# A change to a kernel

A Trainium2 kernel in raw Bass. Each change is traced through the code before it is run; then its result is given, and at the end why.

## The inputs

From the reference program:

~~~python
kernel_name = 'mk_recurrent_d1_jaxref_r2_96d178'
~~~

The reference program's inputs, by name, type and shape:

~~~text
L0_attn_x: float32 [8, 1024, 512]
L0_attn_local_qkv_w: float32 [512, 384]
L0_attn_sparse_qkv_w: float32 [512, 384]
L0_attn_memory_bank: float32 [64, 128]
L0_attn_memory_proj_w: float32 [512, 128]
L0_attn_mem_out_w: float32 [256, 128]
L0_attn_mem_out_b: float32 [128]
L0_attn_pred_in_w: float32 [512, 128]
L0_attn_pred_in_b: float32 [128]
L0_attn_pred1_w: float32 [128, 256]
L0_attn_pred1_b: float32 [256]
L0_attn_pred2_w: float32 [256, 128]
L0_attn_pred2_b: float32 [128]
L0_attn_warboss_w: float32 [512, 512]
L0_attn_warboss_b: float32 [512]
L0_ffn_w1: float32 [512, 2048]
L0_ffn_b1: float32 [2048]
L0_ffn_w2: float32 [2048, 512]
L0_ffn_b2: float32 [512]
~~~

## The kernel

This version passes the check below. Parts that the changes do not touch are left out, as marked.

~~~python
from contextlib import ExitStack
import concourse.bass as bass
from concourse import mybir
F32 = mybir.dt.float32
F32R = mybir.dt.float32r
I32 = mybir.dt.int32
ALU = mybir.AluOpType
ACT = mybir.ActivationFunctionType
AX_X = mybir.AxisListType.X
P = 128
B, S, D = 8, 1024, 512
HD, MEM = 128, 64
WIDTH = 2048
KT = D // P
HALF = 512
TILES = S // P
HTILES = HALF // P
CH = WIDTH // P
TOPK = max(1, int(S * 0.1))
ROUNDS = (TOPK + 7) // 8
ROUNDS_S = (TOPK // 2 + 7) // 8
SCALE = HD ** -0.5
EPS = 1e-5
LOWEST, HIGHEST = -3.0e38, 3.0e38
RSQRT_SEED = float(0x5F3759DF)
NEWTON = 3
LO_ROW = 32
MP, PI, QL, QS, KL, KS, VL, VS = range(8)
JOBS = ["mp", "pi", "ql", "ms", "p1a", "p1b", "qs", "wt", "kl", "ret", "p2", "ks",
        "mo", "tr0", "tr1", "tr2", "tr3", "v01", "v23"]
NJ = len(JOBS)
BANKS = 8
U_KS, U_KL, U_VL, U_VS = 0, 2, 4, 6
T_QL, T_QS, T_MEM, T_PRED = range(4)
def wait_alone(eng, sem, value, passed):
    eng.wait_ge(sem, value)
    eng.sem_inc(passed, 1)
def product(nc, out, w_hi, w_lo, x_hi, x_lo, first, last):
    nc.tensor.matmul(out, w_hi, x_hi, start=first, stop=False)
    nc.tensor.matmul(out, w_hi, x_lo, start=False, stop=False)
    return nc.tensor.matmul(out, w_lo, x_hi, start=False, stop=last)
def build(nc, x, w, out):
    xnT_d = nc.dram_tensor("xnT_scratch", [2 * B, P, KT, HALF], F32)
    kv_d = nc.dram_tensor("kv_scratch", [B, P, 8, HALF], F32)
    tile_d = nc.dram_tensor("tile_scratch", [B * TILES, P, 4, P], F32)
    with ExitStack() as outer:
        def sb(name, shape, dt):
            return outer.enter_context(nc.sbuf_tensor(name, shape, dt))
        ident = sb("ident", [P, P], F32)
        ww_hi = sb("ww_hi", [P, KT, D], F32R)
        ww_lo = sb("ww_lo", [P, KT, D], F32R)
        rows = sb("rows", [P, D], F32R)
        pick = sb("pick", [P, 2, P], F32R)
        w2 = sb("w2", [P, CH, D], F32)
        b1 = sb("b1", [P, CH], F32)
        stage1(nc, x, w, xnT_d, kv_d, tile_d, ident, ww_hi, ww_lo, rows, pick, w2, b1)
        stage2(nc, x, w, xnT_d, kv_d, tile_d, ident, ww_hi, ww_lo, rows, pick, w2, b1, out)
def stage1(nc, x, w, xnT_d, kv_d, tile_d, ident, ww_hi, ww_lo, rows, pick, w2, b1):
    XP, PIN, WT, RET = range(4)
    LO = ["xp", "pin", "wt", "gelu", "ret"]
    KV_SLOT = {"ks": 0, "kl": 1}
    PER = 2 * NJ
    SM_LOADS = 9
    CONSTS = 7
    WK_LOADS = 4
    with ExitStack() as ctx:
        def sb(name, shape, dt):
            return ctx.enter_context(nc.sbuf_tensor(name, shape, dt))
        def sem(name):
            return ctx.enter_context(nc.semaphore(name))
        wp_hi = sb("wp_hi", [P, KT, 8 * P], F32R)
        wp_lo = sb("wp_lo", [P, KT, 8 * P], F32R)
        staged = w2[:, :, :].rearrange("p c n -> p (c n)")
        wp = staged[:, 0:KT * 8 * P].rearrange("p (k n) -> p k n", k=KT)
        ww = staged[:, KT * 8 * P:KT * 8 * P + KT * D].rearrange("p (k n) -> p k n", k=KT)
        sm = sb("sm", [P, 7, P], F32)
        sm_hi = sb("sm_hi", [P, 7, P], F32R)
        sm_lo = sb("sm_lo", [P, 7, P], F32R)
        bkT = sb("bkT", [P, MEM], F32)
        bkT_s = sb("bkT_s", [P, 2, MEM], F32R)
        pick32 = sb("pick32", [P, 2, P], F32)
        rows32 = sb("rows32", [P, D], F32)
        b_pi = sb("b_pi", [P, 1], F32)
        b_p1 = sb("b_p1", [P, 2], F32)
        b_p2 = sb("b_p2", [P, 1], F32)
        b_mo = sb("b_mo", [P, 1], F32)
        xin = sb("xin1", [P, HTILES, D], F32)
        stats = sb("stats", [P, HTILES, 6], F32)
# ... lines 89 to 95 left out
        xnT_lo = sb("xnT1_lo", [P, 2, KT, HALF], F32R)
        act32 = sb("act32", [P, 2, HALF], F32)
        act_hi = sb("act_hi", [P, 4, HALF], F32R)
        act_lo = sb("act_lo", [P, 4, HALF], F32R)
        gelu = sb("gelu", [P, 2, HALF], F32)
        gelu_hi = sb("gelu_hi", [P, 2, HALF], F32R)
        gelu_lo = sb("gelu_lo", [P, 2, HALF], F32R)
        nmx = sb("nmx", [P, HTILES], F32)
        esum = sb("esum", [P, HTILES], F32)
        mscore = sb("mscore", [P, HTILES, MEM], F32)
        einv = sb("einv", [P, HTILES], F32)
        we = sb("we", [P, HTILES, MEM], F32)
        tiles_out = sb("tiles_out", [P, HTILES, 4, P], F32)
        kv_out = sb("kv_out", [P, 4, HALF], F32)
        ps = ctx.enter_context(nc.psum_tensor("ps1", [P, BANKS, 512], F32))
        w_in = [sem(f"w_in{k}") for k in range(KT)]
        ww_in = sem("ww_in")
        sm_in = sem("sm_in")
        rows_in = sem("rows_in")
        w2_in = sem("w2_in")
        consts = sem("consts")
        w_h = sem("w_h")
        w_split = sem("w_split")
        rows_h = sem("rows_h")
        sm_split = sem("sm_split")
        bkT_ps = sem("bkT_ps")
        bkT_out = sem("bkT_out")
        bkT_split = sem("bkT_split")
        x_in = sem("x_in")
        ln_step = sem("ln_step")
        xn_ready = sem("xn_ready")
# ... lines 127 to 139 left out
        def done(n, name):
            return KT + n * NJ + JOBS.index(name) + 1
        def bank(hh, name):
            return (KT + hh * NJ + JOBS.index(name)) % BANKS
        def bank_free(b, hh, name):
            p = hh * NJ + JOBS.index(name)
            own = [q for q in range(-KT, p) if (q - p) % BANKS == 0]
            if isinstance(b, int):
                return KT + own[-1] + 1 if own else None
            near = max(q for q in range(p - BANKS - PER, p) if
                       (q >= 0 and (q - p) % BANKS == 0) or (q < 0 and (q + PER - p) % BANKS == 0))
            return KT + b * PER + near + 1
        def lo(n, name):
            return n * len(LO) + LO.index(name) + 1
        def first(n):
            return isinstance(n, int) and n == 0
        with nc.Block() as block:
            @block.sync
            def _(sp):
                lq, sq = w["local_qkv_w"], w["sparse_qkv_w"]
                sp.dma_start(xin[:, :, :], x[0, 0:HALF, :].rearrange("(t p) d -> p t d", p=P)).then_inc(x_in, 16)
                for k in range(KT):
                    r = slice(k * P, (k + 1) * P)
                    sp.dma_start(wp[:, k, 0:P], w["memory_proj_w"][r, :]).then_inc(w_in[k], 16)
                    sp.dma_start(wp[:, k, P:2 * P], w["pred_in_w"][r, :]).then_inc(w_in[k], 16)
                    pairs = wp[:, k, 2 * P:8 * P].rearrange("p (i h n) -> p i h n", h=2, n=P)
                    for head, weights in enumerate((lq, sq)):
                        sp.dma_start(pairs[:, :, head, :], weights[r, :].rearrange("p (i n) -> p i n", n=P))\
                            .then_inc(w_in[k], 16)
                sp.dma_start(ww[:, :, :], w["warboss_w"].rearrange("(k p) n -> p k n", p=P)).then_inc(ww_in, 16)
                sp.wait_ge(xn_ready, 1)
                sp.dma_start(xin[:, :, :], x[0, HALF:S, :].rearrange("(t p) d -> p t d", p=P)).then_inc(x_in, 16)
                sp.wait_ge(w_split, 2 * KT)
                sp.dma_start(w2[:, :, :], w["w2"].rearrange("(c p) n -> p c n", p=P)).then_inc(w2_in, 16)
                def steps(b):
                    for hh in range(2):
                        n = 2 * b + hh
                        nb = (b + 1) & (B - 1)
                        wait_alone(sp, xn_ready, n + 2, sp_passed)
                        sp.dma_start(xin[:, :, :],
                                     x[bass.ds(nb, 1), hh * HALF:(hh + 1) * HALF, :]
                                     .rearrange("a (t p) d -> p (a t) d", p=P)).then_inc(x_in, 16)
                        sp.wait_ge(bank_read, KT if first(n) else done(n - 1, "tr3"))
                        sp.dma_start(xnT_d[bass.ds(n, 1), :, :, :].rearrange("a p k n -> p (a k) n"),
                                     xnT[:, :, :]).then_inc(xnT_st, 16)
                        def store_kv(first_slot):
                            own = slice(first_slot, first_slot + 2)
                            sp.dma_start(kv_d[bass.ds(b, 1), :, :, :]
                                         .rearrange("a p (u h) n -> p (a u) h n", h=2)[:, own, hh, :],
                                         kv_out[:, own, :]).then_inc(kv_st, 16)
                        wait_alone(sp, bank_read, done(n, "ks"), sp_passed)
                        store_kv(0)
                        sp.wait_ge(bank_read, done(n, "mo"))
                        sp.dma_start(tile_d[bass.ds(n * HTILES, HTILES), :, :, :].rearrange("t p s n -> p t (s n)"),
                                     tiles_out[:, :, :, :].rearrange("p t s n -> p t (s n)")).then_inc(tiles_st, 16)
                        wait_alone(sp, bank_read, done(n, "v23"), sp_passed)
                        store_kv(2)
                steps(0)
                with sp.Fori(1, B) as b:
                    steps(b)
                sp.wait_ge(xnT_st, 16 * 2 * B)
                sp.wait_ge(kv_st, 16 * 4 * B)
                sp.wait_ge(tiles_st, 16 * 2 * B)
                sp.wait_ge(w2_in, 16)
            @block.gpsimd
            def _(pool):
                pool.memset(rows32[:, :], 0.0).then_inc(consts, 1)
                pool.wait_ge(consts, 1)
                pool.memset(sm[MEM:P, 6, :], 0.0).then_inc(consts, 1)
                pool.wait_ge(consts, 2)
                pool.memset(ident[:, :], 0.0).then_inc(consts, 1)
                pool.wait_ge(consts, 3)
                pool.memset(pick32[:, :, :], 0.0).then_inc(consts, 1)
                pool.wait_ge(consts, 4)
                pool.affine_select(out=ident[:, :], in_=ident[:, :], compare_op=ALU.not_equal, fill=1.0,
                                   base=0, pattern=[[-1, P]], channel_multiplier=1).then_inc(consts, 1)
                for i, row in enumerate((0, LO_ROW)):
                    pool.wait_ge(consts, 5 + i)
                    pool.affine_select(out=pick32[:, :, :], in_=pick32[:, :, :], compare_op=ALU.not_equal, fill=1.0,
                                       base=-row, pattern=[[-1, 2], [0, P]], channel_multiplier=1).then_inc(consts, 1)
                for k in range(2 * KT):
                    pool.wait_ge(w_h, k + 1)
                    lo_, src, hi = ((wp_lo[:, k, :], wp[:, k, :], wp_hi[:, k, :]) if k < KT else
                                    (ww_lo[:, k - KT, :], ww[:, k - KT, :], ww_hi[:, k - KT, :]))
                    pool.tensor_tensor(lo_, src, hi.bitcast(F32), ALU.subtract).then_inc(w_split, 1)
            @block.scalar
            def _(act):
                def column(name):
                    return w[name].rearrange("(p a) -> p a", a=1)
                act.dma_start(sm[:, 0:2, :], w["mem_out_w"].rearrange("(k p) n -> p k n", p=P)).then_inc(sm_in, 16)
                act.dma_start(sm[:, 2:4, :], w["pred1_w"].rearrange("p (k n) -> p k n", k=2)).then_inc(sm_in, 16)
                act.dma_start(sm[:, 4:6, :], w["pred2_w"].rearrange("(k p) n -> p k n", p=P)).then_inc(sm_in, 16)
                act.dma_start(sm[0:MEM, 6, :], w["memory_bank"]).then_inc(sm_in, 16)
                act.dma_start(b_pi[:, :], column("pred_in_b")).then_inc(sm_in, 16)
                act.dma_start(b_p2[:, :], column("pred2_b")).then_inc(sm_in, 16)
                act.dma_start(b_mo[:, :], column("mem_out_b")).then_inc(sm_in, 16)
                with nc.allow_non_contiguous_dma(reason="biases by column"):
                    act.dma_start(b_p1[:, :], w["pred1_b"].rearrange("(k p) -> p k", p=P)).then_inc(sm_in, 16)
                    act.dma_start(b1[:, :], w["b1"].rearrange("(k p) -> p k", p=P)).then_inc(sm_in, 16)
                act.wait_ge(consts, 1)
                for row, bias in ((0, "warboss_b"), (1, "b2"), (LO_ROW, "warboss_b"), (LO_ROW + 1, "b2")):
                    act.dma_start(rows32[row:row + 1, :], w[bias].rearrange("(a n) -> a n", a=1)).then_inc(rows_in, 16)
                for k in range(KT):
                    act.wait_ge(w_in[k], 16 * WK_LOADS)
                    nc.scalar.activation(wp_hi[:, k, :], wp[:, k, :], ACT.Copy).then_inc(w_h, 1)
                act.wait_ge(bkT_ps, 1)
                nc.scalar.activation(bkT[:, :], ps[:, BANKS - 1, 0:MEM], ACT.Copy)
                nc.scalar.activation(bkT_s[:, 0, :], ps[:, BANKS - 1, 0:MEM], ACT.Copy).then_inc(bkT_out, 1)
                act.wait_ge(sm_in, 16 * SM_LOADS)
                for k in range(KT):
                    act.wait_ge(job_done, k + 1)
                    nc.scalar.activation(xnT[:, k, :], ps[:, k, :], ACT.Copy)
                    nc.scalar.activation(xnT_hi[:, 0, k, :], ps[:, k, :], ACT.Copy).then_inc(bank_read, 1)
                act.wait_ge(ww_in, 16)
                for k in range(KT):
                    nc.scalar.activation(ww_hi[:, k, :], ww[:, k, :], ACT.Copy).then_inc(w_h, 1)
                def steps(b):
                    for hh in range(2):
                        n = 2 * b + hh
                        for name in JOBS:
                            src = ps[:, bank(hh, name), :]
                            act.wait_ge(job_done, done(n, name))
                            if name == "mp":
                                nc.scalar.activation(act32[:, XP, :], src, ACT.Copy)
                                last = nc.scalar.activation(act_hi[:, XP, :], src, ACT.Copy)
                            elif name == "pi":
                                nc.scalar.activation(act32[:, PIN, :], src, ACT.Identity, bias=b_pi[:, :])
                                last = nc.scalar.activation(act_hi[:, PIN, :], src, ACT.Identity, bias=b_pi[:, :])
                            elif name == "ret":
                                nc.scalar.activation(act32[:, RET % 2, :], src, ACT.Copy)
                                last = nc.scalar.activation(act_hi[:, RET, :], src, ACT.Copy)
                            elif name == "wt":
                                src = ps[0:MEM, bank(hh, name), :]
                                nc.scalar.activation(act32[0:MEM, WT % 2, :], src, ACT.Copy)
                                last = nc.scalar.activation(act_hi[0:MEM, WT, :], src, ACT.Copy)
                            elif name == "ms":
                                act.wait_ge(max_ready, n + 1)
                                for t in range(HTILES):
                                    last = nc.scalar.activation(we[:, t, :], mscore[:, t, :], ACT.Exp,
                                                                bias=nmx[:, t:t + 1], accum_out=esum[:, t:t + 1])
                            elif name in ("p1a", "p1b"):
                                c = int(name == "p1b")
                                last = nc.scalar.activation(gelu[:, c, :], src, ACT.Gelu, bias=b_p1[:, c:c + 1])
                            elif name in ("ql", "qs", "p2", "mo"):
                                if name == "ql" and not first(n):
                                    act.wait_ge(tiles_st, 16 * n)
                                slot = {"ql": T_QL, "qs": T_QS, "p2": T_PRED, "mo": T_MEM}[name]
                                dst = tiles_out[:, :, slot, :]
                                src = src.rearrange("p (t n) -> p t n", n=P)
                                if name in ("p2", "mo"):
                                    bias = b_p2 if name == "p2" else b_mo
                                    last = nc.scalar.activation(dst, src, ACT.Identity, bias=bias[:, :])
                                else:
                                    last = nc.scalar.activation(dst, src, ACT.Copy)
                            elif name in ("kl", "ks"):
                                if name == "kl" and not first(n):
                                    act.wait_ge(kv_st, 32 * n)
                                last = nc.scalar.activation(kv_out[:, KV_SLOT[name], :], src, ACT.Copy)
                            elif name in ("v01", "v23"):
                                c = 2 * P * int(name == "v23")
                                last = nc.scalar.activation(
                                    kv_out[:, 2:4, c:c + 2 * P].rearrange("p h (t n) -> p t h n", n=P),
                                    src.rearrange("p (t h n) -> p t h n", t=2, h=2), ACT.Copy)
                            else:
                                k = int(name[2])
                                if k == 0:
                                    act.wait_ge(xnT_st, 16 * (n + 1))
                                    act.wait_ge(xlo_ready, KT * (n + 1))
                                nc.scalar.activation(xnT[:, k, :], src, ACT.Copy)
                                last = nc.scalar.activation(xnT_hi[:, 1 - hh, k, :], src, ACT.Copy)
                            last.then_inc(bank_read, 1)
                steps(0)
                with act.Fori(1, B) as b:
                    steps(b)
            @block.vector
            def _(dve):
                def subtract(out, value, hi):
                    return nc.vector.tensor_tensor(out, value, hi.bitcast(F32), ALU.subtract)
                def layer_norm(n):
                    if not first(n):
                        nc.vector.sem_clear(ln_step)
                    dve.wait_ge(x_in, 16 * (n + 1))
                    step = [0]
                    def link(ins):
                        ins.then_inc(ln_step, 1)
                        step[0] = step[0] + 1
                        dve.wait_ge(ln_step, step[0])
                    for t in range(HTILES):
                        last = nc.vector.bn_stats(stats[:, t, :], xin[:, t, :])
                    link(last)
                    for t in range(HTILES):
                        last = nc.vector.bn_aggr(mv[:, t, :], stats[:, t, :])
                    link(last)
                    link(nc.vector.tensor_scalar(var[:, :], mv[:, :, 1], EPS, None, ALU.add))
                    link(nc.vector.tensor_scalar(rstd[:, :].bitcast(I32), var[:, :].bitcast(I32),
                                                 -0.5, RSQRT_SEED, ALU.mult, ALU.add))
                    link(nc.vector.tensor_scalar(var[:, :], var[:, :], -0.5, None, ALU.mult))
                    for _ in range(NEWTON):
                        link(nc.vector.tensor_tensor(nt[:, :], rstd[:, :], rstd[:, :], ALU.mult))
                        link(nc.vector.tensor_tensor(nt[:, :], nt[:, :], var[:, :], ALU.mult))
                        link(nc.vector.scalar_tensor_tensor(out=rstd[:, :], in0=nt[:, :], scalar=1.5, in1=rstd[:, :],
                                                            op0=ALU.add, op1=ALU.mult))
                    for t in range(HTILES):
                        last = nc.vector.tensor_scalar(xn[:, t, :], xin[:, t, :], mv[:, t, 0:1],
                                                       rstd[:, t:t + 1], ALU.subtract, ALU.mult)
                    last.then_inc(xn_ready, 1)
                dve.wait_ge(sm_in, 16 * SM_LOADS)
                dve.wait_ge(consts, CONSTS)
                nc.vector.tensor_copy(sm_hi[:, :, :], sm[:, :, :]).then_inc(sm_split, 1)
                dve.wait_ge(sm_split, 1)
                subtract(sm_lo[:, :, :], sm[:, :, :], sm_hi[:, :, :]).then_inc(sm_split, 1)
                layer_norm(0)
                for k in range(KT):
                    dve.wait_ge(bank_read, k + 1)
                    subtract(xnT_lo[:, 0, k, :], xnT[:, k, :], xnT_hi[:, 0, k, :]).then_inc(xlo_ready, 1)
                dve.wait_ge(bkT_out, 1)
                subtract(bkT_s[:, 1, :], bkT[:, :], bkT_s[:, 0, :]).then_inc(bkT_split, 1)
                dve.wait_ge(rows_in, 16 * 4)
                dve.wait_ge(consts, CONSTS)
                nc.vector.tensor_copy(pick[:, :, :], pick32[:, :, :])
                nc.vector.tensor_copy(rows[:, :], rows32[:, :]).then_inc(rows_h, 1)
                dve.wait_ge(rows_h, 1)
                lo_rows = slice(LO_ROW, 2 * LO_ROW)
                subtract(rows[lo_rows, :], rows32[lo_rows, :], rows[lo_rows, :])
                layer_norm(1)
                def steps(b):
                    for hh in range(2):
                        n = 2 * b + hh
                        for name, slot in (("mp", XP), ("pi", PIN)):
                            dve.wait_ge(bank_read, done(n, name))
                            subtract(act_lo[:, slot, :], act32[:, slot, :], act_hi[:, slot, :]).then_inc(lo_ready, 1)
                        dve.wait_ge(job_done, done(n, "ms"))
                        part = ps[:, bank(hh, "ms"), :].rearrange("p (t i m) -> p t i m", i=2, m=MEM)
                        nc.vector.tensor_copy(mscore[:, :, :], part[:, :, 1, :]).then_inc(ms_step, 1)
                        dve.wait_ge(ms_step, 2 * n + 1)
                        nc.vector.tensor_tensor(mscore[:, :, :], mscore[:, :, :], part[:, :, 0, :], ALU.add)\
                            .then_inc(ms_step, 1)
                        dve.wait_ge(ms_step, 2 * n + 2)
                        nc.vector.tensor_reduce(nmx[:, :], mscore[:, :, :], AX_X, ALU.max,
                                                negate=True).then_inc(max_ready, 1)
                        dve.wait_ge(bank_read, done(n, "ms"))
                        nc.vector.reciprocal(einv[:, :], esum[:, :]).then_inc(inv_ready, 1)
                        dve.wait_ge(inv_ready, n + 1)
                        for t in range(HTILES):
                            last = nc.vector.tensor_scalar(we[:, t, :], we[:, t, :], einv[:, t:t + 1], None, ALU.mult)
                        last.then_inc(wn_ready, 1)
                        dve.wait_ge(bank_read, done(n, "p1b"))
                        nc.vector.tensor_copy(gelu_hi[:, :, :], gelu[:, :, :]).then_inc(ghi_ready, 1)
                        dve.wait_ge(bank_read, done(n, "wt"))
                        subtract(act_lo[0:MEM, WT, :], act32[0:MEM, WT % 2, :], act_hi[0:MEM, WT, :]).then_inc(lo_ready, 1)
                        dve.wait_ge(ghi_ready, n + 1)
                        subtract(gelu_lo[:, :, :], gelu[:, :, :], gelu_hi[:, :, :]).then_inc(lo_ready, 1)
                        dve.wait_ge(bank_read, done(n, "ret"))
                        subtract(act_lo[:, RET, :], act32[:, RET % 2, :], act_hi[:, RET, :]).then_inc(lo_ready, 1)
                        for k in range(KT):
                            dve.wait_ge(bank_read, done(n, f"tr{k}"))
                            subtract(xnT_lo[:, 1 - hh, k, :], xnT[:, k, :], xnT_hi[:, 1 - hh, k, :])\
                                .then_inc(xlo_ready, 1)
                        layer_norm(n + 2)
                steps(0)
                with dve.Fori(1, B) as b:
                    steps(b)
            @block.tensor
            def _(pe):
                pe.wait_ge(sm_in, 16 * SM_LOADS)
                pe.wait_ge(consts, CONSTS)
                nc.tensor.transpose(ps[:, BANKS - 1, 0:MEM], sm[0:MEM, 6, :], ident[0:MEM, 0:MEM]).then_inc(bkT_ps, 1)
                def transposes(k, bk):
                    for t in range(HTILES):
                        last = nc.tensor.transpose(ps[:, bk, t * P:(t + 1) * P], xn[:, t, k * P:(k + 1) * P],
                                                   ident[:, :])
                    return last
                pe.wait_ge(xn_ready, 1)
                for k in range(KT):
                    transposes(k, k).then_inc(job_done, 1)
                pe.wait_ge(w_split, KT)
                pe.wait_ge(sm_split, 2)
                pe.wait_ge(bkT_split, 1)
                def steps(b):
                    for hh in range(2):
                        n = 2 * b + hh
                        pe.wait_ge(xlo_ready, KT * (n + 1))
                        for name in JOBS:
                            bk = bank(hh, name)
                            dst = ps[:, bk, :]
                            free = bank_free(b, hh, name)
                            if free is not None:
                                pe.wait_ge(bank_read, free)
                            columns = {"mp": MP, "pi": PI, "ql": QL, "qs": QS, "kl": KL, "ks": KS}
                            if name in columns:
                                c = slice(columns[name] * P, (columns[name] + 1) * P)
                                for k in range(KT):
                                    last = product(nc, dst, wp_hi[:, k, c], wp_lo[:, k, c], xnT_hi[:, hh, k, :],
                                                   xnT_lo[:, hh, k, :], k == 0, k == KT - 1)
                            elif name == "ms":
                                pe.wait_ge(lo_ready, lo(n, "xp"))
                                for t in range(HTILES):
                                    c = slice(t * P, (t + 1) * P)
                                    nc.tensor.matmul(dst[:, 2 * t * MEM:2 * (t + 1) * MEM], act_hi[:, XP, c],
                                                     bkT_s[:, :, :], start=True, stop=False)
                                    last = nc.tensor.matmul(dst[:, 2 * t * MEM:(2 * t + 1) * MEM], act_lo[:, XP, c],
                                                            bkT_s[:, 0, :], start=False, stop=True)
                            elif name in ("p1a", "p1b"):
                                c = 2 + int(name == "p1b")
                                pe.wait_ge(lo_ready, lo(n, "pin"))
                                last = product(nc, dst, sm_hi[:, c, :], sm_lo[:, c, :], act_hi[:, PIN, :],
                                               act_lo[:, PIN, :], True, True)
                            elif name == "wt":
                                wait_alone(pe, wn_ready, n + 1, pe_passed)
                                for t in range(HTILES):
                                    last = nc.tensor.transpose(ps[0:MEM, bk, t * P:(t + 1) * P], we[:, t, :],
                                                               ident[:, :])
                            elif name == "ret":
                                pe.wait_ge(lo_ready, lo(n, "wt"))
                                last = product(nc, dst, sm_hi[0:MEM, 6, :], sm_lo[0:MEM, 6, :],
                                               act_hi[0:MEM, WT, :], act_lo[0:MEM, WT, :], True, True)
                            elif name == "p2":
                                pe.wait_ge(lo_ready, lo(n, "gelu"))
                                for c in range(2):
                                    last = product(nc, dst, sm_hi[:, 4 + c, :], sm_lo[:, 4 + c, :],
                                                   gelu_hi[:, c, :], gelu_lo[:, c, :], c == 0, c == 1)
                            elif name == "mo":
                                pe.wait_ge(lo_ready, lo(n, "ret"))
                                for c, slot in enumerate((XP, RET)):
                                    last = product(nc, dst, sm_hi[:, c, :], sm_lo[:, c, :], act_hi[:, slot, :],
                                                   act_lo[:, slot, :], c == 0, c == 1)
                            elif name in ("v01", "v23"):
                                v = slice(VL * P, (VS + 1) * P)
                                for tt in range(2):
                                    t = 2 * int(name == "v23") + tt
                                    c = slice(t * P, (t + 1) * P)
                                    for k in range(KT):
                                        last = product(nc, dst[:, tt * 2 * P:(tt + 1) * 2 * P], xnT_hi[:, hh, k, c],
                                                       xnT_lo[:, hh, k, c], wp_hi[:, k, v], wp_lo[:, k, v],
                                                       k == 0, k == KT - 1)
                            else:
                                if name == "tr0":
                                    pe.wait_ge(xn_ready, n + 2)
                                last = transposes(int(name[2]), bk)
                            last.then_inc(job_done, 1)
                steps(0)
                with pe.Fori(1, B) as b:
                    steps(b)
def stage2(nc, x, w, xnT_d, kv_d, tile_d, ident, ww_hi, ww_lo, rows, pick, w2, b1, out):
    HC = CH // HTILES
    BC = 2 * CH
    GAP = 4
    with ExitStack() as ctx:
        def sb(name, shape, dt):
            return ctx.enter_context(nc.sbuf_tensor(name, shape, dt))
        def sem(name):
            return ctx.enter_context(nc.semaphore(name))
# ... lines 492 to 528 left out
        scores = ctx.enter_context(nc.psum_tensor("scores", [P, S], F32))
        hid = ctx.enter_context(nc.psum_tensor("hid", [P, HALF], F32))
        o = ctx.enter_context(nc.psum_tensor("o", [P, D], F32))
        acc = ctx.enter_context(nc.psum_tensor("acc", [P, HTILES, D], F32))
# ... lines 533 to 571 left out
        R_GATES, R_MAX, R_INVERSE = 2, 5, 6
        STEPS = 2 + (2 * ROUNDS - 1) + (2 * ROUNDS_S - 1) + 2
        def known_first(v, least):
            return isinstance(v, int) and v < least
        with nc.Block() as block:
            @block.sync
            def _(sp):
                def load_w1(C, c):
                    if not known_first(C, 2):
                        sp.wait_ge(w1_l, C - 1)
                    sp.dma_start(w1[:, c % 2, :, :], w["w1"].rearrange("(k p) n -> p k n", p=P)
                                 [:, :, (c % CH) * P:(c % CH + 1) * P]).then_inc(w1_in[c % 2], 16)
                def load_kv(b, u, src):
                    before = 8 * b + u - 3
                    if not known_first(before, 1):
                        wait_alone(sp, xn_l, before, sp_passed)
                    sp.dma_start(units[:, u % 4, :], kv_d[bass.ds(src, 1), :, u, :]
                                 .rearrange("a p n -> p (a n)")).then_inc(units_in[u % 4], 16)
                def load_xn(h, k, src):
                    wait_alone(sp, kv_l, 4 * h + k + 1, sp_passed)
                    sp.dma_start(units[:, k, :], xnT_d[bass.ds(src, 1), :, k, :]
                                 .rearrange("a p n -> p (a n)")).then_inc(units_in[k], 16)
                def load_tl(m, src):
                    if not known_first(m, 1):
                        wait_alone(sp, tl_l, m, sp_passed)
                    sp.dma_start(tl[:, :, :], tile_d[bass.ds(src, 1), :, :, :]
                                 .rearrange("a p s n -> p (a s) n")).then_inc(tl_in, 16)
# ... lines 599 to 611 left out
                def load_x(m, b, T):
                    if not known_first(m, 2):
                        wait_alone(sp, fin_ready, m - 1, sp_passed)
                    sp.dma_start(xin[:, T % 2, :], x[bass.ds(b, 1), T * P:(T + 1) * P, :]
                                 .rearrange("a p n -> p (a n)")).then_inc(xr_in[T % 2], 16)
                def store(m, b, T):
                    wait_alone(sp, fin_ready, m + 1, sp_passed)
                    sp.dma_start(out[bass.ds(b, 1), T * P:(T + 1) * P, :].rearrange("a p n -> p (a n)"),
                                 gate[:, T % HTILES, :]).then_inc(out_st[T % HTILES], 16)
# ... lines 621 to 648 left out
                slots(0)
                with sp.Fori(1, B) as b:
                    slots(b)
                for T in range(HTILES, TILES):
# ... lines 653 to 661 left out
            def _(act):
                def hi(out_, src, ready):
                    return nc.scalar.activation(out_, src, ACT.Copy).then_inc(ready, 1)
                def split_w1(C, c):
                    act.wait_ge(w1_in[c % 2], 8 * (C - c % 2) + 16)
                    hi(w1_hi[:, c % 2, :, :], w1[:, c % 2, :, :], w1_h)
                def split_kv(g, u):
                    act.wait_ge(units_in[u % 4], 8 * (g - u % 4) + 16)
                    hi(kv_hi[:, u, :], units[:, u % 4, :], kv_h)
                def split_xn(h, k):
                    act.wait_ge(units_in[k], 32 * h + 32)
                    hi(xnT_hi[:, k, :], units[:, k, :], xn_h)
                def split_tl(m, parity):
                    act.wait_ge(tl_in, 16 * m + 16)
                    hi(tl_hi[:, parity, :, :], tl[:, :, :], tl_h)
                def sparse_scores(m, parity):
                    act.wait_ge(ss_done, m + 1)
                    if not known_first(m, 2):
                        act.wait_ge(masked, m - 1)
                    nc.scalar.activation(sc[:, parity, :], scores[:, :], ACT.Copy, scale=SCALE).then_inc(sc_ready, 1)
                def chunk(C, c, h_next):
                    act.wait_ge(f1_done, C + 1)
                    if not known_first(C, 2):
                        act.wait_ge(h_l, C - 1)
                        act.wait_ge(f2_done, C - 1)
                    bias = b1[:, c % CH:c % CH + 1]
                    nc.scalar.activation(h32[:, c % 2, :], hid[:, :], ACT.Relu, bias=bias)
                    nc.scalar.activation(h_hi[:, c % 2, :], hid[:, :], ACT.Relu, bias=bias).then_inc(h_h, 1)
                    hi(w2_hi[:, c % 2, :], w2[:, c % CH, :], w2_h)
                    if c % CH == CH - 1:
# ... lines 692 to 694 left out
                def transposed(i):
                    act.wait_ge(tr_done, i + 1)
                    for j in range(2):
                        if not known_first(i, 1):
                            act.wait_ge(pT_l, 2 * i - 1 + j)
                        c = slice(j * 512, (j + 1) * 512)
                        nc.scalar.activation(pT[:, j, :], scores[:, c], ACT.Copy)
                        nc.scalar.activation(pT_s[:, j * HTILES:(j + 1) * HTILES, 0, :],
                                             scores[:, c].rearrange("p (t n) -> p t n", n=P), ACT.Copy)\
                            .then_inc(pT_h, 1)
                def head_out(i, head):
                    act.wait_ge(pv_done, i + 1)
                    nc.scalar.activation(at[:, head, :, :], o[:, 0:2 * P].rearrange("p (i n) -> p i n", n=P), ACT.Copy)
                    nc.scalar.activation(at_hi[:, head, :], o[:, 0:P], ACT.Copy).then_inc(at_h, 1)
                def gates(h):
                    for t in range(HTILES):
                        act.wait_ge(ffn_done, HTILES * h + t + 1)
                        if not known_first(h, 1):
                            act.wait_ge(out_st[t], 16 * h)
                        nc.scalar.activation(gate[:, t, :], acc[:, t, :], ACT.Tanh, scale=0.5).then_inc(tanh_ready, 1)
                def mix(m, t):
                    act.wait_ge(mix_done, m + 1)
                    if not known_first(m, HTILES):
                        act.wait_ge(prod_ready, m - HTILES + 1)
                    nc.scalar.activation(mixed[:, t, :], o[:, :], ACT.Copy, scale=0.5).then_inc(mix_ready, 1)
                split_tl(0, 0)
                split_kv(0, U_KS)
# ... lines 722 to 728 left out
                def sparse_probabilities(m):
                    act.wait_ge(invs_ready, m + 1)
                    nc.scalar.activation(prob[:, 1, :], prob[:, 1, :], ACT.Copy, scale=inv[:, 1:2]).then_inc(pr_ready, 1)
                def slots(b):
                    for T in range(TILES):
# ... lines 734 to 786 left out
            def _(pool):
                def lo(out_, value, hi_, ready):
                    return nc.gpsimd.tensor_tensor(out_, value, hi_.bitcast(F32), ALU.subtract).then_inc(ready, 1)
                def split_w1(C, c):
                    pool.wait_ge(w1_h, C + 1)
                    lo(w1_lo[:, c % 2, :, :], w1[:, c % 2, :, :], w1_hi[:, c % 2, :, :], w1_l)
                def split_kv(g, u):
                    pool.wait_ge(kv_h, g + 1)
                    lo(kv_lo[:, u, :], units[:, u % 4, :], kv_hi[:, u, :], kv_l)
                def split_tl(m, parity):
                    pool.wait_ge(tl_h, m + 1)
                    lo(tl_lo[:, parity, :, :], tl[:, :, :], tl_hi[:, parity, :, :], tl_l)
                def chunk(C, c):
                    pool.wait_ge(h_h, C + 1)
                    lo(h_lo[:, c % 2, :], h32[:, c % 2, :], h_hi[:, c % 2, :], h_l)
                    pool.wait_ge(w2_h, C + 1)
                    lo(w2_lo[:, c % 2, :], w2[:, c % CH, :], w2_hi[:, c % 2, :], w2_l)
                    split_w1(C + 2, c + 2)
                def transposed(i):
                    for j in range(2):
                        pool.wait_ge(pT_h, 2 * i + j + 1)
                        half = slice(j * HTILES, (j + 1) * HTILES)
                        lo(pT_s[:, half, 1, :], pT[:, j, :].rearrange("p (t n) -> p t n", n=P), pT_s[:, half, 0, :], pT_l)
                def head_out(i, head):
                    pool.wait_ge(at_h, i + 1)
                    lo(at[:, head, 0, :], at[:, head, 0, :], at_hi[:, head, :], at_left)
                    pool.wait_ge(at_left, i + 1)
                    nc.gpsimd.tensor_tensor(at_lo[:, head, :], at[:, head, 0, :], at[:, head, 1, :], ALU.add)\
                        .then_inc(at_l, 1)
                def residual(m, T):
                    t = T % HTILES
                    pool.wait_ge(gate_ready, m + 1)
                    pool.wait_ge(mix_ready, m + 1)
                    nc.gpsimd.tensor_tensor(gate[:, t, :], gate[:, t, :], mixed[:, t, :], ALU.mult)\
                        .then_inc(prod_ready, 1)
                    pool.wait_ge(prod_ready, m + 1)
                    pool.wait_ge(xr_in[T % 2], 8 * (m - T % 2) + 16)
                    nc.gpsimd.tensor_tensor(gate[:, t, :], gate[:, t, :], xin[:, T % 2, :], ALU.add)\
                        .then_inc(fin_ready, 1)
# ... lines 826 to 872 left out
                def apply_threshold(m, T):
                    dve.wait_ge(step, 1 + STEPS * (T + 1))
                    dve.wait_ge(es_ready, m + 1)
                    nc.vector.scalar_tensor_tensor(out=prob[:, 1, :], in0=sc[:, T % 2, :], scalar=kth[:, :],
                                                   in1=prob[:, 1, :], op0=ALU.is_ge, op1=ALU.mult,
                                                   accum_out=sums[:, 1:2]).then_inc(masked, 1)
                    dve.wait_ge(masked, m + 1)
                    nc.vector.reciprocal(inv[:, 1:2], sums[:, 1:2]).then_inc(invs_ready, 1)
                def gates(h):
                    for t in range(HTILES):
                        dve.wait_ge(tanh_ready, HTILES * h + t + 1)
                        nc.vector.scalar_tensor_tensor(out=gate[:, t, :], in0=gate[:, t, :], scalar=1.0,
                                                       in1=acc[:, t, :], op0=ALU.add, op1=ALU.mult)\
                            .then_inc(gate_ready, 1)
                def full_max(m):
                    dve.wait_ge(sl_done, m + 1)
                    nc.vector.tensor_reduce(mxl[:, :], scores[:, :], AX_X, ALU.max).then_inc(nml_step, 1)
                    dve.wait_ge(nml_step, m + 1)
                    nc.vector.tensor_scalar(nml[:, :], mxl[:, :], -SCALE, None, ALU.mult).then_inc(nml_ready, 1)
                def full_inverse(m):
                    dve.wait_ge(el_ready, m + 1)
                    nc.vector.reciprocal(inv[:, 0:1], sums[:, 0:1]).then_inc(invl_ready, 1)
                def search(m, T, b):
                    done = [1 + STEPS * T]
                    def count(ins):
                        ins.then_inc(step, 1)
                        done[0] += 1
                        return done[0]
# ... lines 901 to 935 left out
                def gates_of_half(m, T, b):
                    if T % HTILES == 0 and not known_first(m, 1):
                        gates(2 * b + T // HTILES - 1)
                def split_xn(h):
                    for k in range(KT):
                        dve.wait_ge(xn_h, KT * h + k + 1)
                        nc.vector.tensor_tensor(xnT_lo[:, k, :], units[:, k, :], xnT_hi[:, k, :].bitcast(F32),
                                                ALU.subtract).then_inc(xn_l, 1)
# ... lines 944 to 963 left out
            def _(pe):
                def f1(C, c, h):
                    pe.wait_ge(w1_l, C + 1)
                    if not known_first(C, 1):
                        pe.wait_ge(h_h, C)
                    for k in range(KT):
                        if c % CH == 0:
                            pe.wait_ge(xn_l, KT * h + k + 1)
                        last = product(nc, hid[:, :], w1_hi[:, c % 2, k, :], w1_lo[:, c % 2, k, :],
                                       xnT_hi[:, k, :], xnT_lo[:, k, :], k == 0, k == KT - 1)
                    last.then_inc(f1_done, 1)
# ... lines 975 to 989 left out
                def head_scores(parity, slot, unit, done):
                    for j in range(2):
                        last = product(nc, scores[:, j * 512:(j + 1) * 512], tl_hi[:, parity, slot, :],
                                       tl_lo[:, parity, slot, :], kv_hi[:, unit + j, :], kv_lo[:, unit + j, :],
                                       True, True)
                    last.then_inc(done, 1)
                def transposes(i, head):
                    pe.wait_ge(pr_ready, i + 1)
                    for j in range(TILES):
                        last = nc.tensor.transpose(scores[:, j * P:(j + 1) * P], prob[:, head, j * P:(j + 1) * P],
                                                   ident[:, :])
                    last.then_inc(tr_done, 1)
# ... lines 1002 to 1012 left out
                def sparse_head_out(m, b_kv):
                    pe.wait_ge(at_h, 2 * m + 1)
                    pe.wait_ge(kv_l, b_kv)
                    head_out(2 * m + 1, U_VS)
                def mix(m, parity):
                    pe.wait_ge(at_l, 2 * m + 2)
                    for j in range(2):
                        product(nc, o[:, :], at_hi[:, j, :], at_lo[:, j, :], ww_hi[:, j, :], ww_lo[:, j, :],
                                j == 0, False)
                    for j in (T_MEM, T_PRED):
                        product(nc, o[:, :], tl_hi[:, parity, j, :], tl_lo[:, parity, j, :], ww_hi[:, j, :],
                                ww_lo[:, j, :], False, False)
                    nc.tensor.matmul(o[:, :], pick[:, 0, :], rows[:, :], start=False, stop=True)\
                        .then_inc(mix_done, 1)
                def sparse_scores(m, parity, kv_count):
                    pe.wait_ge(tl_l, m + 1)
                    if kv_count is not None:
                        pe.wait_ge(kv_l, kv_count)
                    head_scores(parity, T_QS, U_KS, ss_done)
# ... lines 1032 to 1076 left out
def program(nc, ins, out):
    names = {n.removeprefix("L0_attn_").removeprefix("L0_ffn_"): a for n, a in ins.items()}
    build(nc, names["x"], names, out)
_OUT = ((B, S, D), "float32")
_ORDER = ["L0_attn_x", "L0_attn_local_qkv_w", "L0_attn_sparse_qkv_w", "L0_attn_memory_bank",
# ... lines 1082 to 1084 left out
def kernel(**inputs):
# ... lines 1086 to 1091 left out
    for name in _ORDER:
        a = _np.ascontiguousarray(inputs[name])
        arrays[f"in_{name}"] = a
        args[name] = nc.dram_tensor(f"in_{name}", a.shape, _mybir.dt.from_np(a.dtype), kind="ExternalInput").ap()
    shape, dtype = _OUT
    out = nc.dram_tensor("out_0", shape, _mybir.dt.from_np(_np.dtype(dtype)), kind="ExternalOutput").ap()
# ... lines 1098 to 1101 left out
~~~

## The check

Each version is built for the chip and then run in the instruction-level simulator with its race detector on. The run must end, and the outputs must be finite and agree with the reference within bounds. A version can fail by a data race, a semaphore race, a deadlock, NaN or inf, wrong values, a read of memory that it has not written, or a refusal by the build. The simulator fills memory that was never written with NaN and refuses most reads of bytes that still belong to an earlier tile. The race detector takes semaphore waits and drains, with what follows from them, as order. Queue order serves between TensorE's matmuls and transposes, except in the row-tile case below; on another engine it does not order a compute instruction's write after an earlier compute instruction's read, whatever the distance. It also counts as data races, when nothing orders them, two engines on one PSUM bank and 32-partition quadrant, reads included; two matmuls from different row tiles of one tiling mode into one bank and quadrant; and two Pool instructions in which different Q7 cores both read or both write the same 16 partitions, the cores being counted from each operand's start partition. A wait on an engine's compute instruction covers its earlier compute instructions. Most reads of SBUF or PSUM bytes last written under another tensor's name are refused, padding included.

## Change 1, to the kernel above

~~~diff
--- before.py
+++ after.py
@@ -26,8 +26,8 @@
 NEWTON = 3
 LO_ROW = 32
 MP, PI, QL, QS, KL, KS, VL, VS = range(8)
-JOBS = ["mp", "pi", "ql", "ms", "p1a", "p1b", "qs", "wt", "kl", "ret", "p2", "ks",
-        "mo", "tr0", "tr1", "tr2", "tr3", "v01", "v23"]
+JOBS = ["mp", "pi", "ql", "ms", "p1a", "p1b", "qs", "wt", "kl", "ks", "ret", "p2",
+        "tr0", "tr1", "tr2", "tr3", "mo", "v01", "v23"]
 NJ = len(JOBS)
 BANKS = 8
 U_KS, U_KL, U_VL, U_VS = 0, 2, 4, 6
@@ -62,7 +62,6 @@
     PER = 2 * NJ
     SM_LOADS = 9
     CONSTS = 7
-    WK_LOADS = 4
     with ExitStack() as ctx:
         def sb(name, shape, dt):
             return ctx.enter_context(nc.sbuf_tensor(name, shape, dt))
@@ -108,6 +107,7 @@
         tiles_out = sb("tiles_out", [P, HTILES, 4, P], F32)
         kv_out = sb("kv_out", [P, 4, HALF], F32)
         ps = ctx.enter_context(nc.psum_tensor("ps1", [P, BANKS, 512], F32))
+        mp_in = sem("mp_in")
         w_in = [sem(f"w_in{k}") for k in range(KT)]
         ww_in = sem("ww_in")
         sm_in = sem("sm_in")
@@ -156,16 +156,31 @@
         with nc.Block() as block:
             @block.sync
             def _(sp):
-                lq, sq = w["local_qkv_w"], w["sparse_qkv_w"]
                 sp.dma_start(xin[:, :, :], x[0, 0:HALF, :].rearrange("(t p) d -> p t d", p=P)).then_inc(x_in, 16)
+                for m, name in ((MP, "memory_proj_w"), (PI, "pred_in_w")):
+                    sp.dma_start(wp[:, :, m * P:(m + 1) * P], w[name].rearrange("(k p) n -> p k n", p=P))\
+                        .then_inc(mp_in, 16)
                 for k in range(KT):
-                    r = slice(k * P, (k + 1) * P)
-                    sp.dma_start(wp[:, k, 0:P], w["memory_proj_w"][r, :]).then_inc(w_in[k], 16)
-                    sp.dma_start(wp[:, k, P:2 * P], w["pred_in_w"][r, :]).then_inc(w_in[k], 16)
                     pairs = wp[:, k, 2 * P:8 * P].rearrange("p (i h n) -> p i h n", h=2, n=P)
-                    for head, weights in enumerate((lq, sq)):
-                        sp.dma_start(pairs[:, :, head, :], weights[r, :].rearrange("p (i n) -> p i n", n=P))\
+                    for head, weights in enumerate((w["local_qkv_w"], w["sparse_qkv_w"])):
+                        sp.dma_start(pairs[:, :, head, :],
+                                     weights[k * P:(k + 1) * P, :].rearrange("p (i n) -> p i n", n=P))\
                             .then_inc(w_in[k], 16)
+                def column(name):
+                    return w[name].rearrange("(p a) -> p a", a=1)
+                sp.dma_start(sm[:, 0:2, :], w["mem_out_w"].rearrange("(k p) n -> p k n", p=P)).then_inc(sm_in, 16)
+                sp.dma_start(sm[:, 2:4, :], w["pred1_w"].rearrange("p (k n) -> p k n", k=2)).then_inc(sm_in, 16)
+                sp.dma_start(sm[:, 4:6, :], w["pred2_w"].rearrange("(k p) n -> p k n", p=P)).then_inc(sm_in, 16)
+                sp.dma_start(sm[0:MEM, 6, :], w["memory_bank"]).then_inc(sm_in, 16)
+                sp.dma_start(b_pi[:, :], column("pred_in_b")).then_inc(sm_in, 16)
+                sp.dma_start(b_p2[:, :], column("pred2_b")).then_inc(sm_in, 16)
+                sp.dma_start(b_mo[:, :], column("mem_out_b")).then_inc(sm_in, 16)
+                with nc.allow_non_contiguous_dma(reason="biases by column"):
+                    sp.dma_start(b_p1[:, :], w["pred1_b"].rearrange("(k p) -> p k", p=P)).then_inc(sm_in, 16)
+                    sp.dma_start(b1[:, :], w["b1"].rearrange("(k p) -> p k", p=P)).then_inc(sm_in, 16)
+                sp.wait_ge(consts, 1)
+                for row, bias in ((0, "warboss_b"), (1, "b2"), (LO_ROW, "warboss_b"), (LO_ROW + 1, "b2")):
+                    sp.dma_start(rows32[row:row + 1, :], w[bias].rearrange("(a n) -> a n", a=1)).then_inc(rows_in, 16)
                 sp.dma_start(ww[:, :, :], w["warboss_w"].rearrange("(k p) n -> p k n", p=P)).then_inc(ww_in, 16)
                 sp.wait_ge(xn_ready, 1)
                 sp.dma_start(xin[:, :, :], x[0, HALF:S, :].rearrange("(t p) d -> p t d", p=P)).then_inc(x_in, 16)
@@ -224,32 +239,18 @@
                     pool.tensor_tensor(lo_, src, hi.bitcast(F32), ALU.subtract).then_inc(w_split, 1)
             @block.scalar
             def _(act):
-                def column(name):
-                    return w[name].rearrange("(p a) -> p a", a=1)
-                act.dma_start(sm[:, 0:2, :], w["mem_out_w"].rearrange("(k p) n -> p k n", p=P)).then_inc(sm_in, 16)
-                act.dma_start(sm[:, 2:4, :], w["pred1_w"].rearrange("p (k n) -> p k n", k=2)).then_inc(sm_in, 16)
-                act.dma_start(sm[:, 4:6, :], w["pred2_w"].rearrange("(k p) n -> p k n", p=P)).then_inc(sm_in, 16)
-                act.dma_start(sm[0:MEM, 6, :], w["memory_bank"]).then_inc(sm_in, 16)
-                act.dma_start(b_pi[:, :], column("pred_in_b")).then_inc(sm_in, 16)
-                act.dma_start(b_p2[:, :], column("pred2_b")).then_inc(sm_in, 16)
-                act.dma_start(b_mo[:, :], column("mem_out_b")).then_inc(sm_in, 16)
-                with nc.allow_non_contiguous_dma(reason="biases by column"):
-                    act.dma_start(b_p1[:, :], w["pred1_b"].rearrange("(k p) -> p k", p=P)).then_inc(sm_in, 16)
-                    act.dma_start(b1[:, :], w["b1"].rearrange("(k p) -> p k", p=P)).then_inc(sm_in, 16)
-                act.wait_ge(consts, 1)
-                for row, bias in ((0, "warboss_b"), (1, "b2"), (LO_ROW, "warboss_b"), (LO_ROW + 1, "b2")):
-                    act.dma_start(rows32[row:row + 1, :], w[bias].rearrange("(a n) -> a n", a=1)).then_inc(rows_in, 16)
+                act.wait_ge(mp_in, 32)
                 for k in range(KT):
-                    act.wait_ge(w_in[k], 16 * WK_LOADS)
+                    act.wait_ge(w_in[k], 32)
                     nc.scalar.activation(wp_hi[:, k, :], wp[:, k, :], ACT.Copy).then_inc(w_h, 1)
-                act.wait_ge(bkT_ps, 1)
-                nc.scalar.activation(bkT[:, :], ps[:, BANKS - 1, 0:MEM], ACT.Copy)
-                nc.scalar.activation(bkT_s[:, 0, :], ps[:, BANKS - 1, 0:MEM], ACT.Copy).then_inc(bkT_out, 1)
                 act.wait_ge(sm_in, 16 * SM_LOADS)
                 for k in range(KT):
                     act.wait_ge(job_done, k + 1)
                     nc.scalar.activation(xnT[:, k, :], ps[:, k, :], ACT.Copy)
                     nc.scalar.activation(xnT_hi[:, 0, k, :], ps[:, k, :], ACT.Copy).then_inc(bank_read, 1)
+                act.wait_ge(bkT_ps, 1)
+                nc.scalar.activation(bkT[:, :], ps[:, BANKS - 1, 0:MEM], ACT.Copy)
+                nc.scalar.activation(bkT_s[:, 0, :], ps[:, BANKS - 1, 0:MEM], ACT.Copy).then_inc(bkT_out, 1)
                 act.wait_ge(ww_in, 16)
                 for k in range(KT):
                     nc.scalar.activation(ww_hi[:, k, :], ww[:, k, :], ACT.Copy).then_inc(w_h, 1)
@@ -343,12 +344,12 @@
                         last = nc.vector.tensor_scalar(xn[:, t, :], xin[:, t, :], mv[:, t, 0:1],
                                                        rstd[:, t:t + 1], ALU.subtract, ALU.mult)
                     last.then_inc(xn_ready, 1)
+                layer_norm(0)
                 dve.wait_ge(sm_in, 16 * SM_LOADS)
                 dve.wait_ge(consts, CONSTS)
                 nc.vector.tensor_copy(sm_hi[:, :, :], sm[:, :, :]).then_inc(sm_split, 1)
                 dve.wait_ge(sm_split, 1)
                 subtract(sm_lo[:, :, :], sm[:, :, :], sm_hi[:, :, :]).then_inc(sm_split, 1)
-                layer_norm(0)
                 for k in range(KT):
                     dve.wait_ge(bank_read, k + 1)
                     subtract(xnT_lo[:, 0, k, :], xnT[:, k, :], xnT_hi[:, 0, k, :]).then_inc(xlo_ready, 1)
@@ -401,17 +402,17 @@
                     steps(b)
             @block.tensor
             def _(pe):
-                pe.wait_ge(sm_in, 16 * SM_LOADS)
-                pe.wait_ge(consts, CONSTS)
-                nc.tensor.transpose(ps[:, BANKS - 1, 0:MEM], sm[0:MEM, 6, :], ident[0:MEM, 0:MEM]).then_inc(bkT_ps, 1)
                 def transposes(k, bk):
                     for t in range(HTILES):
                         last = nc.tensor.transpose(ps[:, bk, t * P:(t + 1) * P], xn[:, t, k * P:(k + 1) * P],
                                                    ident[:, :])
                     return last
+                pe.wait_ge(consts, CONSTS)
                 pe.wait_ge(xn_ready, 1)
                 for k in range(KT):
                     transposes(k, k).then_inc(job_done, 1)
+                pe.wait_ge(sm_in, 16 * SM_LOADS)
+                nc.tensor.transpose(ps[:, BANKS - 1, 0:MEM], sm[0:MEM, 6, :], ident[0:MEM, 0:MEM]).then_inc(bkT_ps, 1)
                 pe.wait_ge(w_split, KT)
                 pe.wait_ge(sm_split, 2)
                 pe.wait_ge(bkT_split, 1)
~~~

### Trace

1. Hunks in the diff's order.
 - `JOBS`: `ks` moves 11→9, `ret` 9→10, `p2` 10→11, tr0..tr3 13..16→12..15, `mo` 12→16. This changes `done`, `bank` and `bank_free` for those names.
 - `WK_LOADS` goes; semaphore `mp_in` is added.
 - SP: memory_proj and pred_in become two whole loads on `mp_in`. `w_in[k]` keeps two loads. The `sm`, bias and `rows32` loads move from ACT to SP.
 - ACT: waits for `mp_in` 32 and `w_in[k]` 32; the bkT copies move behind the xnT copies.
 - DVE: `layer_norm(0)` moves before the `sm` split.
 - PE: the xn transposes move before the memory-bank transpose.

2. New loads, shape and legality. `wp[:, :, m * P:(m + 1) * P]` is [128, 4, 128]; a (512, 128) weight as `(k p) n -> p k n` is the same shape. With MP=0 and PI=1, columns 0..255 of each k are covered; `pairs` covers 256..1023. The partition is dim 0 on the SBUF side and the last dim is contiguous. The moved loads keep their operands, and SP issues plain HWDGE copies as ACT did. All of `wp` is written.

3. Does each wait mean full arrival? `mp_in` gets 2×16=32, `w_in[k]` 2×16=32, `sm_in` 9×16=144, `rows_in` 4×16=64. Each is waited at its total, so the mixing of partial increments that the Trainium skill's DMA page warns of cannot satisfy a wait early. ACT's copy of `wp[:, k, :]` stands behind both `mp_in` and `w_in[k]`. Pool's subtraction of `wp` waits for `w_h`, which follows from them. Closed.

4. What did ACT lose with the moved block? Its `consts` wait ordered only the `rows32` loads behind the Pool memset, and SP now has `sp.wait_ge(consts, 1)` before them. The memset of `sm[MEM:P, 6, :]` touches partitions 64..127; the load touches 0..63. DVE reads all of `sm` after `sm_in` 144 and `consts` 7. ACT's biases stand behind its retained `act.wait_ge(sm_in, 16 * SM_LOADS)`, and `rows32` is read by DVE after `rows_in` 64 and `consts` 7.

5. Prologue, can it lock? SP reaches `xn_ready` 1 needing only `consts` 1. DVE's `layer_norm(0)` needs `x_in` 16, the first SP load. PE needs `consts` 7 and `xn_ready` 1, then gives `job_done` 1..4. ACT needs the loads, then `job_done` k+1, and gives `bank_read` 1..4. PE meanwhile needs `sm_in`, then gives `bkT_ps`. ACT copies, giving `bkT_out`; DVE has finished its four xnT_lo by then and gives `bkT_split`. `w_split` 4 comes from Pool after ACT's first four `w_h`. `layer_norm(1)` needs `x_in` 32, issued after `xn_ready` 1. No cycle.

6. Bank 7. The memory-bank transpose writes bank 7, while the xn transposes write 0..3. Could `ms` (p=3, bank (4+3)%8=7) overwrite it while ACT reads? `bank_free(0, 0, "ms")` is None, but PE passes `pe.wait_ge(bkT_split, 1)` first, which follows `bkT_out`, after ACT's two reads. This also separates the 64-row transpose from `ms` in that bank. Jobs 0..2 use banks 4..6, unused so far. p1a (p=4) uses bank 0 and waits `bank_read` 1.

7. Reading `ident` and `xn`: PE has `consts` 7 ahead of `transposes`, and `xn_ready` 1. `ln_step` is first cleared in `layer_norm(1)`, after DVE itself waited for every link of `layer_norm(0)`. Closed.

8. Bank rotation after reordering. The formula counts positions, not names. `ret` n=0: p=10, bank 6; the previous user is p=2, wait 4+2+1=7. `mo` n=0: p=16, bank 4, previous p=8, wait 13. For b=1, `mp`: q=-6 (38-6=32, job tr1 of hh=1, bank 36%8=4), wait 4+38-6+1=37, and done of that job is 4+19+13+1=37. The last, b=7 hh=1 `v23`: p=37, near 29, same bank 1. ACT increments once per job in the JOBS order, and for `ms` only after `max_ready`, which covers DVE's reads of that bank. Changes of tiling mode (`ret` with 64 rows) in a bank are separated by these waits.

9. Is any job before its input? DVE yields `lo_ready` as xp, pin, wt, gelu, ret: n=0 values 1..5. `ret` at 10 waits 3; `p2` at 11 waits 4; `mo` at 16 waits 5. DVE gets to ret's subtract after `done(n,"ret")`, before the tr subtracts, so it is not waiting for a tr when `mo` needs it. The tr jobs need `xn_ready` n+2, given in the previous half. No cycle in n=0, n=7 or n=15.

10. tr before `mo`: does ACT's overwrite hurt? It writes `xnT_hi[:, 1 - hh]`; remaining PE jobs v01 and v23 read `hh`, and `mo` reads `act_hi`. Readers of the other half were n-1's jobs, finished before job_done of tr0, since the Trainium skill's TensorE page has matmuls completing in program order. `xnT` itself is guarded by `xnT_st` 16(n+1) and `xlo_ready` 4(n+1). SP issues that store before waiting for `ks`, so ACT at tr0 does not wait in a ring. `act_hi`/`act32` are rewritten at n+1's `mp`, whose PE job stands behind `xlo_ready` 4(n+2), after DVE's RET subtract, and behind `mo` in PE order.

11. Output buffers. The tile store waits `done(n,"mo")`; ql 2, qs 6, p2 11 and mo 16 are all covered. The next ql waits `tiles_st` 16(n+1) in its half. `store_kv(0)` waits for `ks` (9), behind `kl` (8); `store_kv(2)` waits `v23`. The next kl waits all 2(n+1) stores. SP's waits occur in rising order 9, 16, 18. Closed.

12. DVE's `layer_norm(n+2)` rewrites `xn` after `bank_read` for tr3, hence after PE's reads. `gelu` is rewritten at n+1 after `xlo_ready` 4(n+2) has passed DVE's old reads. Stage 2 does not use JOBS in the printed lines; parts of it and of `kernel` are left out and untouched.

13. Weighing: no fault followed from any step. The riskiest access is `ms` overwriting bank 7 after the late bkT copies, closed by `pe.wait_ge(bkT_split, 1)`; next is `mo` behind the tr jobs, closed by `lo(n, "ret")` and the position-based bank waits. The forecast is that the version passes.

Verdict before the run: it passes the check (chance of passing: 94 in 100).

### Result

The version passed the check.

## Why change 1 passed

A near version failed with a data race:

~~~text
RaceCondition: Single-core race (core 0)
READ(ident) without proper synchronization with prior op WRITE(ident) which is Pool instruction #10, but this READ is only synchronized with Pool instructions through #4.
Prior Instruction I-221 :  PL TensorScalarAffineSelect out=[dt.float32@ident_set:[[128, 128], [1, 128]]] in=[R[Pool_val_1065353216_222], dt.float32@ident_set:[[128, 128], [1, 128]]] base=0 pattern=[[-1, 128]] channel_multiplier=1 compare_op=AluOpType.not_equal fill_value=nan  update:S[consts]++1
[cut]
~~~

From that version to this one (the hunks that bear on the fault; 2 others are left out):

~~~diff
--- before.py
+++ after.py
@@ -408,9 +408,9 @@
                                                    ident[:, :])
                     return last
+                pe.wait_ge(consts, CONSTS)
                 pe.wait_ge(xn_ready, 1)
                 for k in range(KT):
                     transposes(k, k).then_inc(job_done, 1)
                 pe.wait_ge(sm_in, 16 * SM_LOADS)
-                pe.wait_ge(consts, CONSTS)
                 nc.tensor.transpose(ps[:, BANKS - 1, 0:MEM], sm[0:MEM, 6, :], ident[0:MEM, 0:MEM]).then_inc(bkT_ps, 1)
                 pe.wait_ge(w_split, KT)
~~~

The easiest place to break was the first read of `ident`. The change puts the xn transposes ahead of the memory-bank transpose, and `transposes` reads `ident[:, :]`, which Pool writes by memset (`consts` 3) and then by `affine_select` (`consts` 5). `xn_ready` 1 comes from DVE's `layer_norm(0)`, which waits for `x_in` and its own `ln_step` only, so it says nothing about Pool. The line that holds is `pe.wait_ge(consts, CONSTS)` placed before `pe.wait_ge(xn_ready, 1)`: 7 covers both writes.

The near version had that wait after the four `transposes(k, k)` and after `sm_in`. Its message names READ(ident) against the Pool affine select I-221 (Pool instruction #10), ordered only through #4. The reader is cut from the message; it is likely an xn transpose, the only `ident` read ahead of the late wait. In the passing kernel the same wait stood at the top of the PE block. The SP and ACT hunks move loads and the bkT copies and give PE no order with Pool's writes of `ident` ahead of the xn transposes.

The rule comes from the message and the check: only semaphore waits and drains, with what follows from them, order two engines. The Bass rules likewise require a cross-engine wait. The near version on a chip is not run.

The trace in hindsight. The forecast was right. Step 7 decided it: "PE has `consts` 7 ahead of `transposes`" is the line whose lateness failed in the near version. It took one line there, and step 13 ranked the bank 7 overwrite and `mo` as riskier, so the place most easily broken was not named as such. The recounted bank waits (7, 13, 37, 37) and the semaphore totals (32, 32, 144, 64) agree with the code. The pass settles for the simulator the doubts over the late bkT copies in bank 7, the prologue order, and `mo` behind the tr jobs. Step 12 noted the left-out stage 2 and `kernel` lines, but no verdict rested on them.

To carry over. When work on one engine is moved ahead of another block, list every constant it reads and check that the wait for that constant's writer still stands before the first read. A wait on a different producer that has not itself waited for Pool, here `xn_ready` 1 from DVE's `layer_norm(0)`, does not cover Pool's writes.
